# A change to a kernel

A Trainium2 kernel in Tile for eight cores. Each change is traced through the code before it is run; then its result is given, and at the end why.

## The inputs

From the reference program:

~~~python
kernel_name = 'mk_decoder_postln_d1_seqx_r4_e13aba'
~~~

The reference program's inputs, by name, type and shape, before any split over the cores:

~~~text
x: bfloat16 [32, 112, 256]
ctx_1024: bfloat16 [32, 375, 256]
L0_attn_Wq: bfloat16 [256, 256]
L0_attn_bq: bfloat16 [256]
L0_attn_Wk: bfloat16 [256, 256]
L0_attn_bk: bfloat16 [256]
L0_attn_Wv: bfloat16 [256, 256]
L0_attn_bv: bfloat16 [256]
L0_attn_Wo: bfloat16 [256, 256]
L0_attn_bo: bfloat16 [256]
L0_xattn_Wq: bfloat16 [256, 256]
L0_xattn_bq: bfloat16 [256]
L0_xattn_Wk: bfloat16 [256, 256]
L0_xattn_bk: bfloat16 [256]
L0_xattn_Wv: bfloat16 [256, 256]
L0_xattn_bv: bfloat16 [256]
L0_xattn_Wo: bfloat16 [256, 256]
L0_xattn_bo: bfloat16 [256]
L0_ffn_w_gate: bfloat16 [768, 256]
L0_ffn_w_up: bfloat16 [768, 256]
L0_ffn_w_down: bfloat16 [256, 768]
~~~

## The kernel

This version passes the check below. Parts that the changes do not touch are left out, as marked.

~~~python
import numpy as np
import ml_dtypes
from concourse import mybir
import concourse.bass as bass
F32 = mybir.dt.float32
BF = mybir.dt.bfloat16
I16 = mybir.dt.int16
AF = mybir.ActivationFunctionType
OP = mybir.AluOpType
AX = mybir.AxisListType
GROUPS = [list(range(8))]
ALL8 = ("core_a", "core_b", "hbm")
NB, L, S, D, H, DI = 4, 112, 375, 256, 16, 768
ST = 3
SP = S // ST
# ... lines 16 to 22 left out
        "L0_ffn_w_down": (None, ALL8),
    }
def _consts():
    slopes = (np.float32(1.0) / np.float32(2.0) ** (np.arange(H, dtype=np.float32) / np.float32(H))).astype(np.float32)
    kb = np.zeros((128, 4, L), np.float32)
    rel = (np.arange(L) - (L - 1)).astype(np.float64)
    for m in range(4):
        for g in range(4):
            rest = 4.0 * slopes[m * 4 + g].astype(np.float64) * rel
            for t in range(3):
                part = rest.astype(np.float32).astype(ml_dtypes.bfloat16).astype(np.float64)
                kb[32 * g + 16 + t, m] = part.astype(np.float32)
                rest = rest - part
    par = (np.arange(128) // 16) % 2
    mask = np.stack([par == 0, par == 1], 1).astype(np.float32)
    onesd = np.zeros((128, 3, 16), np.float32)
    onesd[:, 0] = 1.0
    onesd[:, 2] = 1.0
    ident = np.eye(128, dtype=np.float32)
    ia = np.zeros((128, L), np.float32)
    ia[:L] = np.eye(L)
    ia[L] = 1.0
# ... lines 45 to 51 stand in the diff
    g = lambda n: ins[n][tuple(slice(None) for _ in ins[n].shape)]
    c1_np, c2_np = _consts()
    c1_d = nc.inline_tensor(c1_np, name="c1_tab")
    c2_d = nc.inline_tensor(c2_np, name="c2_tab")
    w_loc = nc.dram_tensor("ffn_gu_loc", [128, 384], BF)
    w_all = nc.dram_tensor("ffn_gu_all", [8, 128, 384], BF)
    d_loc = nc.dram_tensor("ffn_d_loc", [96, 256], BF)
    d_all = nc.dram_tensor("ffn_d_all", [8, 96, 256], BF)
    from contextlib import ExitStack
    with ExitStack() as es:
        cp = es.enter_context(tc.tile_pool(name="cp", bufs=1))
        wk = es.enter_context(tc.tile_pool(name="wk", bufs=2))
        sm = es.enter_context(tc.tile_pool(name="sm", bufs=4))
        as_ = ExitStack()
        ap = as_.enter_context(tc.tile_pool(name="ap", bufs=1))
        aw = as_.enter_context(tc.tile_pool(name="aw", bufs=2))
        U32 = mybir.dt.uint32
        junk = ap.tile([128, 512], BF, name="junk")
        nc.vector.memset(junk[:].bitcast(U32), 0)
        wpad = ap.tile([128, 2, 2, H, 32], BF, name="wpad")
# ... lines 72 to 79 stand in the diff
        nc.gpsimd.memset(neghalf[:], -0.5)
        fw = ap.tile([128, 704], BF, name="fw")
        nc.gpsimd.memset(fw[:].bitcast(U32), 0)
        xs = cp.tile([L + 1, NB, D], BF, name="xs")
        nc.sync.dma_start(out=xs[:L], in_=g("x").rearrange("b p c -> p b c"))
        identb_t = cp.tile([128, 128], BF, name="identb")
        nc.scalar.dma_start(out=identb_t[:], in_=c1_d[:])
        identb = identb_t[:]
        def wload(eng, name):
            t = cp.tile([128, 2, D], BF, name="w_" + name)
            eng.dma_start(out=t[:], in_=g(name).rearrange("(k p) n -> p k n", p=128))
            return t
        wq_s = wload(nc.sync, "L0_attn_Wq")
        wk_s = wload(nc.scalar, "L0_attn_Wk")
        c2 = cp.tile([128, 48 + 4 * L + L + 2], BF, name="c2")
        nc.sync.dma_start(out=c2[:], in_=c2_d[:])
        onesd = c2[:, 0:48]
        kb = c2[:, 48:48 + 4 * L].rearrange("p (m j) -> p m j", m=4)
        ia = c2[:, 48 + 4 * L:48 + 5 * L]
        mask = c2[:, 48 + 5 * L:48 + 5 * L + 2]
        bqv = g("L0_attn_bq").rearrange("(m h d) -> h d m", m=4, h=4)
        for i in range(4):
            (nc.sync if i % 2 else nc.scalar).dma_start(out=bqp16[32 * i:32 * i + 16, :], in_=bqv[i])
        wv_s = wload(nc.scalar, "L0_attn_Wv")
        ctxs = ap.tile([SP, NB, ST, D], BF, name="ctxs")
        def ctx_load(b):
            nc.sync.dma_start(out=ctxs[:, b], in_=g("ctx_1024")[b].rearrange("(p t) c -> p t c", t=ST))
        ctx_load(0)
        wk_c = wload(nc.scalar, "L0_xattn_Wk")
        brow = cp.tile([128, 2, D], BF, name="brow")
        nc.gpsimd.dma_start(out=brow[:, 0], in_=g("L0_attn_bv").partition_broadcast(128))
        wv_c = wload(nc.scalar, "L0_xattn_Wv")
        ctx_load(1)
        bcol16 = cp.tile([128, 2], BF, name="bcol16")
        nc.gpsimd.dma_start(out=bcol16[:], in_=g("L0_xattn_bk").rearrange("(k p) -> p k", p=128))
        nc.gpsimd.dma_start(out=brow[:, 1], in_=g("L0_xattn_bv").partition_broadcast(128))
        nc.gpsimd.dma_start(out=xs[L:L + 1, :, :], in_=g("L0_attn_bo").unsqueeze(0).unsqueeze(0).to_broadcast([1, NB, D]))
        wo_s = wload(nc.sync, "L0_attn_Wo")
        wq_c = wload(nc.sync, "L0_xattn_Wq")
        ctx_load(2)
        wo_c = wload(nc.sync, "L0_xattn_Wo")
        ctx_load(3)
        x1 = cp.tile([L + 1, NB, D], BF, name="x1")
        nc.gpsimd.dma_start(out=x1[L:L + 1, :, :], in_=g("L0_xattn_bo").unsqueeze(0).unsqueeze(0).to_broadcast([1, NB, D]))
        nc.gpsimd.dma_start(out=fw[0:96, 0:256], in_=g("L0_ffn_w_gate"))
        nc.gpsimd.dma_start(out=fw[0:96, 256:512], in_=g("L0_ffn_w_up"))
        nc.gpsimd.dma_start(out=fw[:, 512:704].rearrange("p (k i) -> p k i", k=2), in_=g("L0_ffn_w_down").rearrange("(k p) i -> p k i", p=128))
        identf_t = cp.tile([128, 128], F32, name="identf")
        nc.gpsimd.tensor_copy(identf_t[:], identb)
        identf = identf_t[:]
        bqp = cp.tile([128, 4], F32, name="bqp")
        nc.vector.tensor_copy(bqp[:], bqp16[:])
        bcol = cp.tile([128, 2], F32, name="bcol")
        xT = ap.tile([128, 2, NB * L], BF, name="xT")
        ctxT = ap.tile([128, 2, NB, ST, SP], BF, name="ctxT")
        qT = ap.tile([128, 4, NB * L], BF, name="qT")
# ... lines 136 to 141 stand in the diff
        wg = cp.tile([128, 4, 8, 96], BF, name="wg")
        wd = cp.tile([128, 6, D], BF, name="wd")
        ps1 = ExitStack()
        pmm = ps1.enter_context(tc.tile_pool(name="pmm", bufs=4, space=bass.MemoryType.PSUM))
        psc = ps1.enter_context(tc.tile_pool(name="psc", bufs=2, space=bass.MemoryType.PSUM))
        def mm_tile(shape, dt=F32):
            return pmm.tile(shape, dt, name="mm", tag="mm")
# ... lines 149 to 202 stand in the diff
            ag = sm.tile([L, 2], F32, name="ag")
            nc.vector.bn_aggr(ag[:], st[:])
            ve = sm.tile([L, 1], F32, name="ve")
            nc.vector.tensor_scalar(ve[:], ag[:, 1:2], 1e-5, None, OP.add)
# ... lines 207 to 389 stand in the diff
        ones2 = cp.tile([2, 128], F32, name="ones2")
        nc.gpsimd.memset(ones2[:], 1.0 / QMAX)
        pf = es.enter_context(tc.tile_pool(name="pf", bufs=6, space=bass.MemoryType.PSUM, reuse_waits="tile"))
        pe = es.enter_context(tc.tile_pool(name="pe", bufs=2, space=bass.MemoryType.PSUM, reuse_waits="tile"))
        def gmax(mx, n, name, floor):
            P = mx.shape[0]
            tp = pe.tile([n, 128], F32, name="ex", tag="ex")
            nc.tensor.transpose(tp[:, :P], mx, identf[:P, :P])
            snd = cp.tile([n, 1], F32, name="snd_" + name)
            nc.vector.tensor_reduce(snd[:], tp[:, :P], AX.X, OP.max)
            rcv = cp.tile([n, 9], F32, name="rcv_" + name)
            if floor is None:
                nc.gpsimd.memset(rcv[:, 8:9], 1e-12 * QMAX)
            else:
                nc.vector.tensor_scalar(rcv[:, 8:9], floor[:n], 1e-12 * QMAX, None, OP.mult)
            with tc.collective(replica_groups=GROUPS, shared_outs=[rcv[:, 0:8]], sems=1) as cc:
                (rs_,) = cc.sems
                inc = cc.remote_dma_broadcast_einops(rcv[:, 0:8], snd[:], remote_sem=rs_, repeat="R p f -> S p (R f)")
                cc.wait_inc(rs_, inc, acquire=[rcv[:, 0:8]])
            sc = cp.tile([128, n], F32, name="s_" + name)
            if n == 1:
                bc = pe.tile([128, 9], F32, name="ex3", tag="ex")
                nc.tensor.matmul(bc[:], ones1[:], rcv[:], start=True, stop=True)
                nc.vector.tensor_reduce(sc[:], bc[:], AX.X, OP.max)
            else:
                dg = cp.tile([n, n, 9], F32, name="dg_" + name)
                nc.vector.tensor_tensor(dg[:], rcv[:].unsqueeze(1).to_broadcast([n, n, 9]), identf[:n, :n].unsqueeze(2).to_broadcast([n, n, 9]), OP.mult)
                bc = pe.tile([128, n, 9], F32, name="ex3", tag="ex")
                nc.tensor.matmul(bc[:].rearrange("p a r -> p (a r)"), ones2[:n], dg[:].rearrange("p a r -> p (a r)"), start=True, stop=True)
                nc.vector.tensor_reduce(sc[:], bc[:], AX.X, OP.max)
            inv = cp.tile([128, n], F32, name="i_" + name)
            nc.vector.reciprocal(inv[:], sc[:])
            return sc, inv
        N = NB * L
        mx1 = sm.tile([L, 1], F32, name="mx1")
        nc.vector.tensor_reduce(mx1[:], x2m[:], AX.X, OP.max)
        s1, i1_ = gmax(mx1[:], 1, "x", None)
        xqi = fp.tile([128, 2, N], I16, name="xqi")
        xqb = fp.tile([128, 2, N], BF, name="xqb")
        for k in range(2):
            nc.vector.tensor_scalar(xqi[:, k], x2T[:, k], i1_[:], None, OP.mult)
            nc.vector.tensor_scalar(xqb[:, k], xqi[:, k], s1[:], None, OP.mult)
        fj = fp.tile([128, 512], BF, name="fjunk")
        nc.gpsimd.memset(fj[:].bitcast(U32), 0)
        warm(7, fj, pf.tile([128, 512], F32, name="pt", tag="pt"))
        gu = [fp.tile([128, 6, N], BF, name="gate_b"), fp.tile([128, 6, N], BF, name="up_b")]
        m2 = fp.tile([128, 2, 6], F32, name="m2")
        for u in range(2):
            for j in range(6):
                pt = pf.tile([128, N], F32, name="pt", tag="pt")
                for k in range(2):
                    nc.tensor.matmul(pt[:], wg[:, 2 * k + u].rearrange("p r c -> p (r c)")[:, j * 128:(j + 1) * 128], xqb[:, k], start=k == 0, stop=k == 1)
                nc.scalar.copy(gu[u][:, j], pt[:])
                nc.vector.tensor_reduce(m2[:, u, j:j + 1], gu[u][:, j], AX.X, OP.max, apply_absolute_value=True)
        mx2 = sm.tile([128, 2], F32, name="mx2")
        nc.vector.tensor_reduce(mx2[:], m2[:], AX.X, OP.max)
        s2, i2_ = gmax(mx2[:], 2, "gu", None)
        gi = fp.tile([128, 6, N], I16, name="gi")
        ui = fp.tile([128, 6, N], I16, name="ui")
# ... lines 449 to 455 left out
        for j in range(0, 6, HB):
            nc.vector.tensor_scalar(fl(gi, j), fl(gu[0], j), i2_[:, 0:1], None, OP.mult)
            nc.scalar.activation(fl(sg, j), fl(gi, j), AF.Sigmoid, scale=s2[:, 0:1])
        for j in range(0, 6, HB):
            nc.vector.tensor_scalar(fl(ui, j), fl(gu[1], j), i2_[:, 1:2], None, OP.mult)
        t3 = fp.tile([128, 1], F32, name="t3")
        nc.vector.tensor_scalar(t3[:], s2[:, 0:1], 1.0 / 65536.0, None, OP.mult)
        t3r = fp.tile([128, 1], F32, name="t3r")
        nc.vector.reciprocal(t3r[:], t3[:])
        def absmax(src, j, dst, tag):
            n = HB * N
            a = fp.tile([128, n], I16, name="am_" + tag, tag="am", bufs=2)
            nc.vector.tensor_scalar(a[:], fl(src, j).bitcast(I16), 0x7FFF, None, OP.bitwise_and)
            v = a[:].bitcast(BF)
            lvl = 0
            while n > 224:
                n //= 2
                o_ = fp.tile([128, n], BF, name=f"am{lvl}_" + tag, tag=f"am{lvl}", bufs=2)
# ... lines 474 to 476 left out
            nc.vector.tensor_reduce(dst, v, AX.X, OP.max)
        for j in range(0, 6, HB):
            nc.vector.tensor_scalar(fl(si, j), fl(sg, j), 65536.0, 65535.0, OP.mult, OP.min)
            nc.vector.tensor_tensor(fl(g2, j), fl(si, j), fl(gi, j), OP.mult)
            absmax(g2, j, m3[:, j // HB:j // HB + 1], "g")
        mx3 = sm.tile([128, 1], F32, name="mx3")
        nc.vector.tensor_reduce(mx3[:], m3[:], AX.X, OP.max)
        s3, f3 = gmax(mx3[:], 1, "g2", t3r)
        g3 = fp.tile([128, 6, N], I16, name="g3")
# ... lines 486 to 497 left out
        s4u, f4 = gmax(mx4[:], 1, "o", t4r)
# ... lines 499 to 505 left out
        warm(7, fj, pf.tile([128, 512], F32, name="pt", tag="pt"))
        yb = fp.tile([L, NB, D], BF, name="yb")
        for b in range(NB):
            py = pf.tile([L, D], F32, name="py", tag="pt")
# ... lines 510 to 515 left out
        with tc.collective(replica_groups=GROUPS, shared_outs=[ya[:]], sems=1) as cc:
            (rs_,) = cc.sems
            inc = cc.remote_dma_broadcast_einops(ya[:], yb[:].rearrange("p b c -> p (b c)"), remote_sem=rs_, repeat="R p f -> S p R f")
            cc.wait_inc(rs_, inc, acquire=[ya[:]])
        ov = out.rearrange("(r b) p c -> p r b c", r=8)
        for r in range(8):
            eng = nc.sync if r % 2 == 0 else nc.scalar
            eng.dma_start(out=ov[:, r], in_=ya[:, r].rearrange("p (b c) -> p b c", b=NB))
~~~

## The check

Each version is built for the chip and then run in the instruction-level simulator with its race detector on. The run must end, and the outputs must be finite and agree with the reference within bounds. A version can fail by a data race, a semaphore race, a deadlock, NaN or inf, wrong values, a read of memory that it has not written, or a refusal by the build. The simulator fills memory that was never written with NaN and refuses most reads of bytes that still belong to an earlier tile. Tile gives a tile its slot at its first write; tiles of one tag take their slots in the order in which the code first writes them, while other ready work may be reordered; a deadlock over slots is found when the kernel is built.

## Change 1, to the kernel above

~~~diff
--- before.py
+++ after.py
@@ -45,7 +45,85 @@
     c1 = ident.astype(ml_dtypes.bfloat16)
     c2 = np.concatenate([onesd.reshape(128, 48), kb.reshape(128, 4 * L), ia, mask], 1).astype(ml_dtypes.bfloat16)
     return c1, c2
-ZPE = {(b, t) for b in range(4) for t in range(3) if t != 0}
+class Plan:
+    def __init__(self, slots):
+        self.tasks, self.slots = {}, slots
+    def add(self, name, eng, dur, fn, deps=(), alloc=None, uses=(), at=0, boost=0):
+        engs = eng if isinstance(eng, dict) else {eng: dur}
+        self.tasks[name] = dict(name=name, engs=engs, fn=fn, deps=list(deps), alloc=alloc, uses=list(uses), at=at, boost=boost)
+    def order(self):
+        T = self.tasks
+        owner = {t["alloc"][1]: n for n, t in T.items() if t["alloc"]}
+        users = {}
+        for n, t in T.items():
+            for u in t["uses"]:
+                t["deps"].append(owner[u])
+                users.setdefault(u, []).append(n)
+        succ = {n: [] for n in T}
+        for n, t in T.items():
+            for d in t["deps"]:
+                succ[d].append(n)
+        tail = {}
+        def path(n):
+            if n not in tail:
+                tail[n] = min(T[n]["engs"].values()) + max([150 + path(s) for s in succ[n]], default=0)
+            return tail[n]
+        for n in T:
+            path(n)
+        lat = lambda e: 200 if e == "PE" else 150
+        free, end, on, out = {}, {}, {}, []
+        slot_free = {p: [0] * k for p, k in self.slots.items()}
+        held = {}
+        left = {u: set(v) for u, v in users.items()}
+        todo = dict(T)
+        while todo:
+            best = None
+            for n, t in todo.items():
+                if any(d not in end for d in t["deps"]):
+                    continue
+                ready = max([t["at"]] + [end[d] + (0 if on[d] == "PE" and list(t["engs"]) == ["PE"] else lat(on[d])) for d in t["deps"]])
+                if t["alloc"]:
+                    sf = slot_free[t["alloc"][0]]
+                    if not sf:
+                        continue
+                    ready = max(ready, min(sf))
+                for e, d in t["engs"].items():
+                    st = max(ready, free.get(e, 0))
+                    key = (st - t["boost"] - min(400, 0), -tail[n])
+                    cand = (st, st + d, n, e)
+                    if best is None:
+                        best = (cand, tail[n] + t["boost"])
+                    else:
+                        (bs, be, bn, beng), bt = best
+                        if bn == n:
+                            if st + d < be:
+                                best = (cand, tail[n] + t["boost"])
+                        elif e == beng:
+                            hi, lo = (st, bs) if tail[n] + t["boost"] > bt else (bs, st)
+                            mine = tail[n] + t["boost"] > bt
+                            if (mine and st <= bs + 60) or (not mine and st + 60 < bs):
+                                best = (cand, tail[n] + t["boost"])
+                        elif st < bs:
+                            best = (cand, tail[n] + t["boost"])
+            assert best is not None, list(todo)
+            (st, en, n, e), _ = best
+            t = todo.pop(n)
+            free[e], end[n], on[n] = en, en, e
+            out.append((st, len(out), t, e))
+            if t["alloc"]:
+                p, tok = t["alloc"]
+                sf = slot_free[p]
+                sf.remove(min(sf))
+                held[tok] = p
+            for u in t["uses"]:
+                left[u].discard(n)
+                if not left[u]:
+                    slot_free[held[u]].append(max(end[x] for x in users[u]) + 180)
+        out.sort(key=lambda r: r[:2])
+        return out
+    def emit(self):
+        for _, _, t, e in self.order():
+            t["fn"](e)
 def kernel(tc, ins, outs):
     nc = tc.nc
     out = outs[0]
@@ -72,8 +150,8 @@
         nc.gpsimd.memset(wpad[:].rearrange("p a k h e -> p (a k h) e")[:, :, 16:32].bitcast(U32), 0)
         bqp16 = ap.tile([128, 4], BF, name="bqp16")
         nc.vector.memset(bqp16[:], 1.0)
-        vs = ap.tile([L, NB, 8, 3, 16], BF, name="vs")
-        nc.gpsimd.memset(vs[:].rearrange("p b a c d -> p (b a) c d")[:, :, 1].bitcast(U32), 0)
+        vs = ap.tile([L, NB, H, 17], BF, name="vs")
+        nc.gpsimd.memset(vs[:].rearrange("p b h d -> p (b h) d")[:, :, 16:17], 1.0)
         vcd = ap.tile([SP, NB, ST, 8, 3, 16], BF, name="vcd")
         nc.gpsimd.memset(vcd[:].rearrange("p b t a c d -> p (b t a) c d")[:, :, 1].bitcast(U32), 0)
         neghalf = cp.tile([128, 1], F32, name="neghalf")
@@ -136,6 +214,8 @@
         kT = ap.tile([128, 4, NB * L], BF, name="kT")
         kcT = ap.tile([128, 2, NB, ST, SP], BF, name="kcT")
         vc = ap.tile([SP, NB, ST, D], BF, name="vc")
+        rzs = ap.tile([L, NB, H], F32, name="rzs")
+        zc = ap.tile([SP, NB, ST, 2, 4, 2], F32, name="zc")
         x2 = cp.tile([L, NB, D], F32, name="x2")
         x2m = cp.tile([L, NB], F32, name="x2m")
         x2T = cp.tile([128, 2, NB * L], F32, name="x2T")
@@ -149,54 +229,277 @@
         def warm(n, src, pool_tile):
             for _ in range(n):
                 nc.tensor.matmul(pool_tile[:, :512], src[:, 0:128], src[:, 0:512], start=True, stop=True)
-        warm(5, junk, mm_tile([128, 512]))
+        PLAN = Plan({"mm": 4, "sc": 2})
+        add = PLAN.add
+        P_ = {}
+        W_ = {}
+        def mm(tok, shape, dt=F32):
+            P_[tok] = mm_tile(shape, dt)
+            return P_[tok]
+        def copy(e, dst, src_):
+            if e == "ACT":
+                nc.scalar.copy(dst, src_)
+            else:
+                nc.vector.tensor_copy(dst, src_)
+        mmul = nc.tensor.matmul
+        def t_warm(e):
+            warm(5, junk, mm("warm", [128, 512]))
+        add("warm", "PE", 2100, t_warm, alloc=("mm", "warm"))
+        add("warm_", "SP", 0, lambda e: None, uses=["warm"])
+        xsb, idb = xs, identb
         for k in range(2):
-            tp = mm_tile([128, NB * L], BF)
-            for b in range(NB):
-                nc.tensor.transpose(tp[:, b * L:(b + 1) * L], xs[:L, b, k * 128:(k + 1) * 128], identb[:L, :L])
-            if k == 0:
-                nc.vector.tensor_copy(xT[:, k], tp[:])
-            else:
-                nc.scalar.copy(xT[:, k], tp[:])
+            def f(e, k=k):
+                tp = mm(f"xt{k}", [128, NB * L], BF)
+                for b in range(NB):
+                    nc.tensor.transpose(tp[:, b * L:(b + 1) * L], xs[:L, b, k * 128:(k + 1) * 128], identb[:L, :L])
+            add(f"xt{k}", "PE", 500, f, alloc=("mm", f"xt{k}"), at=2400, deps=["warm"])
+            add(f"xT{k}", {"DVE": 300} if k == 0 else {"ACT": 424}, 0, lambda e, k=k: copy(e, xT[:, k], P_[f"xt{k}"][:]), uses=[f"xt{k}"], at=0 if k == 0 else 6600 - 424)
         for i, w in enumerate([wq_s, wk_s]):
-            nc.vector.tensor_copy(wpad[:, i, :, :, 0:16], w[:].rearrange("p k (h d) -> p k h d", h=H))
+            add(f"wpad{i}", "DVE", 202, lambda e, i=i, w=w: nc.vector.tensor_copy(wpad[:, i, :, :, 0:16], w[:].rearrange("p k (h d) -> p k h d", h=H)), at=3700)
+        add("bqp", "DVE", 70, lambda e: nc.vector.tensor_copy(bqp[:], bqp16[:]), at=6000)
+        add("bcol", "DVE", 70, lambda e: nc.vector.tensor_copy(bcol[:], bcol16[:]), at=6000)
         for m in range(4):
-            pq = mm_tile([128, NB * L])
+            for i, nm in enumerate("qk"):
+                def f(e, m=m, i=i, nm=nm):
+                    p = mm(f"p{nm}{m}", [128, NB, L])
+                    for k in range(2):
+                        mmul(p[:].rearrange("p b j -> p (b j)"), wpad[:, i, k].rearrange("p h e -> p (h e)")[:, m * 128:(m + 1) * 128], xT[:, k], start=k == 0, stop=k == 1)
+                add(f"p{nm}{m}", "PE", 380, f, deps=["xT0", "xT1", f"wpad{i}"], alloc=("mm", f"p{nm}{m}"))
+            add(f"qT{m}", "ACT", 518, lambda e, m=m: nc.scalar.activation(qT[:, m], P_[f"pq{m}"][:].rearrange("p b j -> p (b j)"), AF.Identity, bias=bqp[:, m:m + 1], scale=1.0), deps=["bqp"], uses=[f"pq{m}"])
+            add(f"kT{m}", "DVE", 535, lambda e, m=m: nc.vector.tensor_tensor(kT[:, m].rearrange("p (b j) -> p b j", b=NB), P_[f"pk{m}"][:], kb[:, m].unsqueeze(1).to_broadcast([128, NB, L]), OP.add), uses=[f"pk{m}"])
+        def vsl(t, h):
+            v = t.rearrange("p a c d -> p a (c d)")
+            return v[:, h // 2, 16 * (h % 2):16 * (h % 2) + 32]
+        sp16 = lambda a: a.rearrange("p (h d) -> p h d", h=H)
+        sp4 = lambda a: a.rearrange("p (a c d) -> p a c d", a=8, c=2)
+        def add_ln(pre, py_tok, b, dst, deps_dst):
+            def f1(e):
+                W_[pre + "st"] = sm.tile([L, 6], F32, name="st")
+                nc.vector.bn_stats(W_[pre + "st"][:], P_[py_tok][:])
+            def f2(e):
+                W_[pre + "ag"] = sm.tile([L, 2], F32, name="ag")
+                nc.vector.bn_aggr(W_[pre + "ag"][:], W_[pre + "st"][:])
+            def f3(e):
+                W_[pre + "ve"] = sm.tile([L, 1], F32, name="ve")
+                nc.vector.tensor_scalar(W_[pre + "ve"][:], W_[pre + "ag"][:, 1:2], 1e-5, None, OP.add)
+            def f4(e):
+                W_[pre + "rs"] = sm.tile([L, 1], F32, name="rs")
+                nc.gpsimd.tensor_tensor(W_[pre + "rs"][:], W_[pre + "ve"][:], neghalf[:L], OP.pow)
+            def f5(e):
+                nc.vector.tensor_scalar(dst, P_[py_tok][:], W_[pre + "ag"][:, 0:1], W_[pre + "rs"][:], OP.subtract, OP.mult)
+            add(pre + "bn", "DVE", 331, f1, uses=[py_tok])
+            add(pre + "ag", "DVE", 75, f2, deps=[pre + "bn"])
+            add(pre + "ve", "DVE", 69, f3, deps=[pre + "ag"])
+            add(pre + "rs", "POOL", 505, f4, deps=[pre + "ve"])
+            add(pre + "ln", "DVE", 452, f5, deps=[pre + "rs"] + deps_dst, uses=[py_tok])
+        e_s, e_c, qc = {}, {}, {}
+        for b in range(NB):
+            bs = slice(b * L, (b + 1) * L)
+            def f(e, b=b, bs=bs):
+                pv = mm(f"pv{b}", [L, D])
+                for k in range(2):
+                    mmul(pv[:], xT[:, k, bs], wv_s[:, k], start=k == 0, stop=k == 1)
+            add(f"pv{b}", "PE", 220, f, deps=["xT0", "xT1"], alloc=("mm", f"pv{b}"), at=6500)
+            add(f"vs{b}", "DVE", 335, lambda e, b=b: nc.vector.tensor_tensor(vs[:, b, :, 0:16], sp16(P_[f"pv{b}"][:]), sp16(brow[:L, 0]), OP.add), uses=[f"pv{b}"], at=6500)
+            for gp in range(2):
+                def f(e, b=b, gp=gp, bs=bs):
+                    sp = psc.tile([128, 2, 512], F32, name="sc", tag="sc")
+                    P_[f"ss{b}{gp}"] = sp
+                    for m in range(4):
+                        for gg in range(2):
+                            r = 32 * (gp * 2 + gg)
+                            mmul(sp[:L, gg, m * L:(m + 1) * L], kT[r:r + 32, m, bs], qT[r:r + 32, m, bs], start=True, stop=True)
+                def fe(e, b=b, gp=gp):
+                    if b not in e_s:
+                        e_s[b] = ap.tile([L, 4, 4, L], BF, name=f"e_s{b}")
+                    nc.scalar.activation(e_s[b][:, gp * 2:gp * 2 + 2].rearrange("p g m q -> p g (m q)"), P_[f"ss{b}{gp}"][:L, :, :4 * L], AF.Exp, scale=0.25)
+                add(f"ss{b}{gp}", "PE", 330, f, deps=[f"qT{m}" for m in range(4)] + [f"kT{m}" for m in range(4)], alloc=("sc", f"ss{b}{gp}"))
+                add(f"se{b}{gp}", "ACT", 798, fe, uses=[f"ss{b}{gp}"])
+            def f(e, b=b):
+                uz = mm(f"uz{b}", [L, H, 17])
+                for h in range(H):
+                    mmul(uz[:, h], e_s[b][:, h % 4, h // 4], vs[:, b, h], start=True, stop=True)
+            add(f"uz{b}", "PE", 1000, f, deps=[f"se{b}0", f"se{b}1", f"vs{b}"], alloc=("mm", f"uz{b}"))
+            add(f"rs{b}", "DVE", 169, lambda e, b=b: nc.vector.reciprocal(rzs[:, b], P_[f"uz{b}"][:, :, 16]), uses=[f"uz{b}"])
+            def f(e, b=b):
+                W_[f"an{b}"] = aw.tile([L, H, 16], BF, name="an", bufs=3)
+                nc.vector.tensor_tensor(W_[f"an{b}"][:], P_[f"uz{b}"][:, :, 0:16], rzs[:, b].unsqueeze(2).to_broadcast([L, H, 16]), OP.mult)
+            add(f"an{b}", "DVE", 330, f, deps=[f"rs{b}"], uses=[f"uz{b}"])
+            def f(e, b=b):
+                tp = mm(f"at_{b}", [128, 2, L], BF)
+                an = W_[f"an{b}"][:].rearrange("p h d -> p (h d)")
+                for k in range(2):
+                    nc.tensor.transpose(tp[:, k], an[:, k * 128:(k + 1) * 128], identb[:L, :L])
+            add(f"at_{b}", "PE", 110, f, deps=[f"an{b}"], alloc=("mm", f"at_{b}"))
+            def f(e, b=b):
+                W_[f"at{b}"] = aw.tile([128, 2, L], BF, name="at", bufs=3)
+                copy(e, W_[f"at{b}"][:], P_[f"at_{b}"][:])
+            add(f"at{b}", {"DVE": 181, "ACT": 260}, 0, f, uses=[f"at_{b}"])
+            def f(e, b=b):
+                py = mm(f"py{b}", [L, D])
+                for k in range(2):
+                    mmul(py[:], W_[f"at{b}"][:, k], wo_s[:, k], start=k == 0, stop=False)
+                mmul(py[:], ia[:L + 1], xs[:, b], start=False, stop=True)
+            add(f"py{b}", "PE", 330, f, deps=[f"at{b}"], alloc=("mm", f"py{b}"))
+            add_ln(f"s{b}", f"py{b}", b, x1[:L, b], [])
+            def f(e, b=b):
+                tp = mm(f"x1t{b}", [128, 2, L], BF)
+                for k in range(2):
+                    nc.tensor.transpose(tp[:, k], x1[:L, b, k * 128:(k + 1) * 128], identb[:L, :L])
+            add(f"x1t{b}", "PE", 110, f, deps=[f"s{b}ln"], alloc=("mm", f"x1t{b}"))
+            def f(e, b=b):
+                W_[f"x1T{b}"] = aw.tile([128, 2, L], BF, name="x1T", bufs=3)
+                copy(e, W_[f"x1T{b}"][:], P_[f"x1t{b}"][:])
+            add(f"x1T{b}", {"DVE": 181, "ACT": 260}, 0, f, uses=[f"x1t{b}"])
+            def f(e, b=b):
+                pq = mm(f"pc{b}", [128, 2, L])
+                for m in range(2):
+                    for k in range(2):
+                        mmul(pq[:, m], wq_c[:, k, m * 128:(m + 1) * 128], W_[f"x1T{b}"][:, k], start=k == 0, stop=k == 1)
+            add(f"pc{b}", "PE", 200, f, deps=[f"x1T{b}"], alloc=("mm", f"pc{b}"))
+            def f(e, b=b):
+                q = ap.tile([128, 2, 2, L], BF, name=f"qc{b}")
+                nc.vector.tensor_tensor(q[:], P_[f"pc{b}"][:].unsqueeze(2).to_broadcast([128, 2, 2, L]), mask.unsqueeze(1).unsqueeze(3).to_broadcast([128, 2, 2, L]), OP.mult)
+                qc[b] = q
+            add(f"qc{b}", "DVE", 535, f, uses=[f"pc{b}"])
+            t0 = [7500, 8500, 10500, 12000][b]
             for k in range(2):
-                nc.tensor.matmul(pq[:], wpad[:, 0, k].rearrange("p h e -> p (h e)")[:, m * 128:(m + 1) * 128], xT[:, k], start=k == 0, stop=k == 1)
-            nc.scalar.activation(qT[:, m], pq[:], AF.Identity, bias=bqp[:, m:m + 1], scale=1.0)
-            pk = mm_tile([128, NB, L])
+                def f(e, b=b, k=k):
+                    tp = mm(f"ct{b}{k}", [128, ST, 128], BF)
+                    for t in range(ST):
+                        nc.tensor.transpose(tp[:, t, :SP], ctxs[:, b, t, k * 128:(k + 1) * 128], identb[:SP, :SP])
+                add(f"ct{b}{k}", "PE", 170, f, alloc=("mm", f"ct{b}{k}"), at=t0, deps=["xt0"])
+                add(f"cT{b}{k}", {"DVE": 260, "ACT": 363}, 0, lambda e, b=b, k=k: copy(e, ctxT[:, k, b], P_[f"ct{b}{k}"][:, :, :SP]), uses=[f"ct{b}{k}"])
+            for m in range(2):
+                def f(e, b=b, m=m):
+                    pk = mm(f"ck{b}{m}", [128, ST * SP])
+                    for k in range(2):
+                        mmul(pk[:], wk_c[:, k, m * 128:(m + 1) * 128], ctxT[:, k, b].rearrange("p t s -> p (t s)"), start=k == 0, stop=k == 1)
+                def fk(e, b=b, m=m):
+                    dst, src_ = kcT[:, m, b].rearrange("p t s -> p (t s)"), P_[f"ck{b}{m}"][:]
+                    if e == "ACT":
+                        nc.scalar.activation(dst, src_, AF.Identity, bias=bcol[:, m:m + 1], scale=1.0)
+                    else:
+                        nc.vector.tensor_scalar(dst, src_, bcol[:, m:m + 1], None, OP.add)
+                add(f"ck{b}{m}", "PE", 320, f, deps=[f"cT{b}0", f"cT{b}1"], alloc=("mm", f"ck{b}{m}"))
+                add(f"kc{b}{m}", {"ACT": 457, "DVE": 516}, 0, fk, deps=["bcol"], uses=[f"ck{b}{m}"])
+            for t in range(ST):
+                def f(e, b=b, t=t):
+                    pv = mm(f"cv{b}{t}", [SP, D])
+                    for k in range(2):
+                        mmul(pv[:], ctxT[:, k, b, t], wv_c[:, k], start=k == 0, stop=k == 1)
+                add(f"cv{b}{t}", "PE", 220, f, deps=[f"cT{b}0", f"cT{b}1"], alloc=("mm", f"cv{b}{t}"))
+                add(f"vc{b}{t}", "DVE", 335, lambda e, b=b, t=t: nc.vector.tensor_tensor(vc[:, b, t], P_[f"cv{b}{t}"][:], brow[:SP, 1], OP.add), uses=[f"cv{b}{t}"])
+            for t in range(ST):
+                for gp in range(2):
+                    def f(e, b=b, t=t, gp=gp):
+                        sp = psc.tile([128, 2, 512], F32, name="sc", tag="sc")
+                        P_[f"cs{b}{t}{gp}"] = sp
+                        for m in range(2):
+                            for gg in range(2):
+                                r = 32 * (gp * 2 + gg)
+                                mmul(sp[:SP, gg, m * 2 * L:(m + 1) * 2 * L], kcT[r:r + 32, m, b, t], qc[b][r:r + 32, m].rearrange("p a l -> p (a l)"), start=True, stop=True)
+                    def fe(e, b=b, t=t, gp=gp):
+                        if b not in e_c:
+                            e_c[b] = ap.tile([SP, ST, 4, 2, 2, L], BF, name=f"e_c{b}")
+                        nc.scalar.activation(e_c[b][:, t, gp * 2:gp * 2 + 2].rearrange("p g m a l -> p g (m a l)"), P_[f"cs{b}{t}{gp}"][:SP, :, :4 * L], AF.Exp, scale=0.25)
+                    add(f"cs{b}{t}{gp}", "PE", 330, f, deps=[f"qc{b}", f"kc{b}0", f"kc{b}1"], alloc=("sc", f"cs{b}{t}{gp}"))
+                    add(f"ce{b}{t}{gp}", "ACT", 798, fe, uses=[f"cs{b}{t}{gp}"])
+                def f(e, b=b, t=t):
+                    pz = mm(f"cz{b}{t}", [128, H, 14])
+                    ev = e_c[b][:, t].rearrange("p g m a l -> p (g m a) l")
+                    for c in range(8):
+                        mmul(pz[:], identb[:SP, :], ev[:, :, c * 14:(c + 1) * 14], start=c == 0, stop=c == 7)
+                add(f"cz{b}{t}", "PE", 760, f, deps=[f"ce{b}{t}0", f"ce{b}{t}1"], alloc=("mm", f"cz{b}{t}"))
+                def f(e, b=b, t=t):
+                    nc.vector.tensor_reduce(zc[:, b, t].rearrange("p m g a -> p g m a"), P_[f"cz{b}{t}"][:SP].rearrange("p (g m a) j -> p g m a j", g=4, m=2), AX.X, OP.add)
+                add(f"zr{b}{t}", "DVE", 298, f, uses=[f"cz{b}{t}"])
+                def f(e, b=b, t=t):
+                    W_[f"rz{b}{t}"] = aw.tile([SP, H], F32, name="rzc", bufs=3)
+                    nc.vector.reciprocal(W_[f"rz{b}{t}"][:], zc[:, b, t].rearrange("p m g a -> p (m g a)"))
+                add(f"rz{b}{t}", "DVE", 169, f, deps=[f"zr{b}{t}"])
+                def f(e, b=b, t=t):
+                    r4 = W_[f"rz{b}{t}"][:].rearrange("p (a c) -> p a c", c=2).unsqueeze(3).to_broadcast([SP, 8, 2, 16])
+                    nc.gpsimd.tensor_tensor(vcd[:, b, t, :, 0:3:2, :], vc[:, b, t].rearrange("p (a c d) -> p a c d", a=8, c=2), r4, OP.mult)
+                add(f"vd{b}{t}", "POOL", 569, f, deps=[f"rz{b}{t}", f"vc{b}{t}"])
+            def f(e, b=b):
+                u = mm(f"cu{b}", [128, 2, L])
+                for m in range(2):
+                    for gg in range(4):
+                        i = 0
+                        for t in range(ST):
+                            for p2 in range(2):
+                                mmul(u[32 * gg:32 * gg + 32, m], vsl(vcd[:, b, t], m * 8 + gg * 2 + p2), e_c[b][:, t, gg, m, p2], start=i == 0, stop=i == 5, tile_position=(0, 32 * gg))
+                                i += 1
+            add(f"cu{b}", "PE", 620, f, deps=[f"vd{b}{t}" for t in range(ST)], alloc=("mm", f"cu{b}"))
+            def f(e, b=b):
+                W_[f"ca{b}"] = aw.tile([128, 2, L], BF, name="atc", bufs=3)
+                copy(e, W_[f"ca{b}"][:], P_[f"cu{b}"][:])
+            add(f"ca{b}", {"DVE": 181, "ACT": 260}, 0, f, uses=[f"cu{b}"])
+            def f(e, b=b):
+                py = mm(f"cy{b}", [L, D])
+                for k in range(2):
+                    mmul(py[:], W_[f"ca{b}"][:, k], wo_c[:, k], start=k == 0, stop=False)
+                mmul(py[:], ia[:L + 1], x1[:, b], start=False, stop=True)
+            add(f"cy{b}", "PE", 330, f, deps=[f"ca{b}"], alloc=("mm", f"cy{b}"))
+            add_ln(f"c{b}", f"cy{b}", b, x2[:, b], [])
+            add(f"xm{b}", "DVE", 331, lambda e, b=b: nc.vector.tensor_reduce(x2m[:, b:b + 1], x2[:, b], AX.X, OP.max, apply_absolute_value=True), deps=[f"c{b}ln"])
+            def f(e, b=b):
+                tp = mm(f"x2t{b}", [128, 2, L])
+                for k in range(2):
+                    nc.tensor.transpose(tp[:, k], x2[:, b, k * 128:(k + 1) * 128], identf[:L, :L])
+            add(f"x2t{b}", "PE", 400, f, deps=[f"c{b}ln"], alloc=("mm", f"x2t{b}"))
+            add(f"x2T{b}", {"ACT": 260, "DVE": 300}, 0, lambda e, b=b, bs=bs: copy(e, x2T[:, :, bs], P_[f"x2t{b}"][:]), uses=[f"x2t{b}"])
+        fwv = fw[:].rearrange("p (n e) -> p n e", e=32)
+        am = ap.tile([128, 22], F32, name="am")
+        ws = ap.tile([128, 22], F32, name="ws")
+        wi = ap.tile([128, 22], F32, name="wi")
+        wqi = ap.tile([128, 22, 32], I16, name="wqi")
+        wdq = ap.tile([128, 22, 32], BF, name="wdq")
+        gup = ap.tile([128, 2, 2, 96], BF, name="gup")
+        dnp = ap.tile([96, 2, 128], BF, name="dnp")
+        wdf = wdq[:].rearrange("p n e -> p (n e)")
+        add("am", "DVE", 802, lambda e: nc.vector.tensor_reduce(am[:], fwv, AX.X, OP.max, apply_absolute_value=True), at=13000)
+        add("ws", "DVE", 80, lambda e: nc.vector.tensor_scalar(ws[:], am[:], 1.0 / 7.0, 1e-12, OP.mult, OP.max), deps=["am"])
+        add("wi", "DVE", 206, lambda e: nc.vector.reciprocal(wi[:], ws[:]), deps=["ws"])
+        bc3 = lambda a: a.unsqueeze(2).to_broadcast([128, 22, 32])
+        add("wqi", "POOL", 1315, lambda e: nc.gpsimd.tensor_tensor(wqi[:], fwv, bc3(wi[:]), OP.mult), deps=["wi"])
+        add("wdq", "POOL", 1315, lambda e: nc.gpsimd.tensor_tensor(wdq[:], wqi[:], bc3(ws[:]), OP.mult), deps=["wqi"])
+        def f(e):
+            tpw = mm("tpw", [128, 2, 2, 96], BF)
             for k in range(2):
-                nc.tensor.matmul(pk[:].rearrange("p b j -> p (b j)"), wpad[:, 1, k].rearrange("p h e -> p (h e)")[:, m * 128:(m + 1) * 128], xT[:, k], start=k == 0, stop=k == 1)
-            nc.vector.tensor_tensor(kT[:, m].rearrange("p (b j) -> p b j", b=NB), pk[:], kb[:, m].unsqueeze(1).to_broadcast([128, NB, L]), OP.add)
-        def self_v(b):
-            pv = mm_tile([L, D])
+                for u in range(2):
+                    nc.tensor.transpose(tpw[:, k, u], wdf[0:96, u * 256 + k * 128:u * 256 + (k + 1) * 128], identb[:96, :96])
+        add("tpw", "PE", 200, f, deps=["wdq"], alloc=("mm", "tpw"))
+        add("gup", {"DVE": 270, "ACT": 380}, 0, lambda e: copy(e, gup[:], P_["tpw"][:]), uses=["tpw"])
+        def f(e):
+            tpd = mm("tpd", [96, 2, 128], BF)
             for k in range(2):
-                nc.tensor.matmul(pv[:], xT[:, k, b * L:(b + 1) * L], wv_s[:, k], start=k == 0, stop=k == 1)
-            sp4 = lambda a: a.rearrange("p (a c d) -> p a c d", a=8, c=2)
-            nc.vector.tensor_tensor(vs[:, b, :, 0:3:2, :], sp4(pv[:]), sp4(brow[:L, 0]), OP.add)
-        def ctx_prep(b):
-            for k in range(2):
-                tp = mm_tile([128, ST, 128], BF)
-                for t in range(ST):
-                    nc.tensor.transpose(tp[:, t, :SP], ctxs[:, b, t, k * 128:(k + 1) * 128], identb[:SP, :SP])
-                if b < 2 and k == 1:
-                    nc.scalar.copy(ctxT[:, k, b], tp[:, :, :SP])
-                else:
-                    nc.vector.tensor_copy(ctxT[:, k, b], tp[:, :, :SP])
-            for m in range(2):
-                pk = mm_tile([128, ST * SP])
-                for k in range(2):
-                    nc.tensor.matmul(pk[:], wk_c[:, k, m * 128:(m + 1) * 128], ctxT[:, k, b].rearrange("p t s -> p (t s)"), start=k == 0, stop=k == 1)
-                if m == 0 or b < 1:
-                    nc.scalar.activation(kcT[:, m, b].rearrange("p t s -> p (t s)"), pk[:], AF.Identity, bias=bcol[:, m:m + 1], scale=1.0)
-                else:
-                    nc.vector.tensor_scalar(kcT[:, m, b].rearrange("p t s -> p (t s)"), pk[:], bcol[:, m:m + 1], None, OP.add)
-            for t in range(ST):
-                pv = mm_tile([SP, D])
-                for k in range(2):
-                    nc.tensor.matmul(pv[:], ctxT[:, k, b, t], wv_c[:, k], start=k == 0, stop=k == 1)
-                nc.vector.tensor_tensor(vc[:, b, t], pv[:], brow[:SP, 1], OP.add)
+                nc.tensor.transpose(tpd[:, k], wdf[:, 512 + k * 96:512 + (k + 1) * 96], identb)
+        add("tpd", "PE", 120, f, deps=["wdq"], alloc=("mm", "tpd"))
+        add("dnp", {"DVE": 200, "ACT": 280}, 0, lambda e: copy(e, dnp[:], P_["tpd"][:]), uses=["tpd"])
+        def f(e):
+            nc.sync.dma_start(out=w_loc[:], in_=gup[:].rearrange("p k u c -> p (k u c)"))
+            nc.sync.dma_start(out=d_loc[:], in_=dnp[:].rearrange("p k c -> p (k c)"))
+        add("wst", "SP", 1200, f, deps=["gup", "dnp"])
+        def f(e):
+            with tc.collective(replica_groups=GROUPS, shared_outs=[w_all[:], d_all[:]], sems=1) as cc:
+                (recv,) = cc.sems
+                i1 = cc.remote_dma_broadcast_einops(w_all[:].flatten(), w_loc[:].flatten(), remote_sem=recv, repeat="R c -> S (R c)")
+                i2 = cc.remote_dma_broadcast_einops(d_all[:].flatten(), d_loc[:].flatten(), remote_sem=recv, repeat="R c -> S (R c)")
+                cc.wait_inc(recv, i1 + i2, acquire=[w_all[:], d_all[:]])
+        add("wbc", "POOL", 600, f, deps=["wst", "wst_"])
+        add("wst_", "DMA", 2500, lambda e: None, deps=["wst"])
+        def f(e):
+            for k4 in range(4):
+                nc.sync.dma_start(out=wg[:, k4], in_=w_all[:, :, k4 * 96:(k4 + 1) * 96].rearrange("r p c -> p r c"))
+            nc.sync.dma_start(out=wd[:], in_=d_all[:].rearrange("r i n -> (r i) n").rearrange("(j p) n -> p j n", p=128))
+        add("wld", "SP", 3000, f, deps=["wbc"])
+        ET = mybir.EngineType
+        with tc.manual_schedule(engines={ET.PE, ET.Activation, ET.DVE, ET.Pool}):
+            PLAN.emit()
+        ps1.close()
+        as_.close()
         def layernorm(h, dst):
             st = sm.tile([L, 6], F32, name="st")
             nc.vector.bn_stats(st[:], h)
@@ -207,183 +510,6 @@
             rs = sm.tile([L, 1], F32, name="rs")
             nc.gpsimd.tensor_tensor(rs[:], ve[:], neghalf[:L], OP.pow)
             nc.vector.tensor_scalar(dst, h, ag[:, 0:1], rs[:], OP.subtract, OP.mult)
-        qc = {}
-        es_t = {}
-        def self_scores(b):
-            e = aw.tile([L, 4, 4, L], BF, name="e_s")
-            for gp in range(2):
-                sp = psc.tile([128, 2, 512], F32, name="sc", tag="sc")
-                for m in range(4):
-                    for gg in range(2):
-                        r = 32 * (gp * 2 + gg)
-                        nc.tensor.matmul(sp[:L, gg, m * L:(m + 1) * L], kT[r:r + 32, m, b * L:(b + 1) * L], qT[r:r + 32, m, b * L:(b + 1) * L], start=True, stop=True)
-                nc.scalar.activation(e[:, gp * 2:gp * 2 + 2].rearrange("p g m q -> p g (m q)"), sp[:L, :, :4 * L], AF.Exp, scale=0.25)
-            es_t[b] = e
-        def vsl(t, h):
-            v = t.rearrange("p a c d -> p a (c d)")
-            return v[:, h // 2, 16 * (h % 2):16 * (h % 2) + 32]
-        def self_out(b):
-            e = es_t[b]
-            uz = mm_tile([128, 2, 2, L])
-            for half in range(2):
-                for kind in range(2):
-                    for cg in range(4):
-                        for p2 in range(2):
-                            h = half * 8 + cg * 2 + p2
-                            w = vsl(vs[:, b], h) if kind == 0 else onesd[:L, 16 * p2:16 * p2 + 32]
-                            nc.tensor.matmul(uz[32 * cg:32 * cg + 32, half, kind], w, e[:, h % 4, h // 4], start=p2 == 0, stop=p2 == 1, tile_position=(0, 32 * cg))
-            rz = aw.tile([128, 2, L], F32, name="rz")
-            nc.vector.reciprocal(rz[:], uz[:, :, 1])
-            at = aw.tile([128, 2, L], BF, name="at")
-            nc.vector.tensor_tensor(at[:], uz[:, :, 0], rz[:], OP.mult)
-            py = mm_tile([L, D])
-            for k in range(2):
-                nc.tensor.matmul(py[:], at[:, k], wo_s[:, k], start=k == 0, stop=False)
-            nc.tensor.matmul(py[:], ia[:L + 1], xs[:, b], start=False, stop=True)
-            layernorm(py[:], x1[:L, b])
-            tp = mm_tile([128, 2, L], BF)
-            for k in range(2):
-                nc.tensor.transpose(tp[:, k], x1[:L, b, k * 128:(k + 1) * 128], identb[:L, :L])
-            x1T = aw.tile([128, 2, L], BF, name="x1T")
-            nc.vector.tensor_copy(x1T[:], tp[:])
-            pq = mm_tile([128, 2, L])
-            for m in range(2):
-                for k in range(2):
-                    nc.tensor.matmul(pq[:, m], wq_c[:, k, m * 128:(m + 1) * 128], x1T[:, k], start=k == 0, stop=k == 1)
-            q = ap.tile([128, 2, 2, L], BF, name=f"qc{b}")
-            nc.vector.tensor_tensor(q[:], pq[:].unsqueeze(2).to_broadcast([128, 2, 2, L]), mask.unsqueeze(1).unsqueeze(3).to_broadcast([128, 2, 2, L]), OP.mult)
-            qc[b] = q
-        ec_t = {}
-        def cross_scores(b, t):
-            if t == 0:
-                ec_t[b] = aw.tile([SP, ST, 4, 2, 2, L], BF, name="e_c")
-            e = ec_t[b]
-            for gp in range(2):
-                sp = psc.tile([128, 2, 512], F32, name="sc", tag="sc")
-                for m in range(2):
-                    for gg in range(2):
-                        r = 32 * (gp * 2 + gg)
-                        nc.tensor.matmul(sp[:SP, gg, m * 2 * L:(m + 1) * 2 * L], kcT[r:r + 32, m, b, t], qc[b][r:r + 32, m].rearrange("p a l -> p (a l)"), start=True, stop=True)
-                nc.scalar.activation(e[:, t, gp * 2:gp * 2 + 2].rearrange("p g m a l -> p g (m a l)"), sp[:SP, :, :4 * L], AF.Exp, scale=0.25)
-        def cross_z(b, t):
-            ev = ec_t[b][:, t].rearrange("p g m a l -> p (g m a) l")
-            z = aw.tile([SP, 2, 4, 2], F32, name="z")
-            zv = z[:].rearrange("p m g a -> p g m a")
-            if (b, t) in ZPE:
-                pz = mm_tile([128, H, 14])
-                for c in range(8):
-                    nc.tensor.matmul(pz[:], identb[:SP, :], ev[:, :, c * 14:(c + 1) * 14], start=c == 0, stop=c == 7)
-                nc.vector.tensor_reduce(zv, pz[:SP].rearrange("p (g m a) j -> p g m a j", g=4, m=2), AX.X, OP.add)
-            else:
-                z1 = aw.tile([SP, H, 56], BF, name="z1")
-                nc.vector.tensor_tensor(z1[:], ev[:, :, 0:56], ev[:, :, 56:112], OP.add)
-                z2 = aw.tile([SP, H, 28], BF, name="z2")
-                nc.vector.tensor_tensor(z2[:], z1[:, :, 0:28], z1[:, :, 28:56], OP.add)
-                z3 = aw.tile([SP, H, 14], BF, name="z3")
-                nc.vector.tensor_tensor(z3[:], z2[:, :, 0:14], z2[:, :, 14:28], OP.add)
-                nc.vector.tensor_reduce(zv, z3[:].rearrange("p (g m a) j -> p g m a j", g=4, m=2), AX.X, OP.add)
-            rz = aw.tile([SP, H], F32, name="rzc")
-            nc.vector.reciprocal(rz[:], z[:].rearrange("p m g a -> p (m g a)"))
-            r4 = rz[:].rearrange("p (a c) -> p a c", c=2).unsqueeze(3).to_broadcast([SP, 8, 2, 16])
-            nc.gpsimd.tensor_tensor(vcd[:, b, t, :, 0:3:2, :], vc[:, b, t].rearrange("p (a c d) -> p a c d", a=8, c=2), r4, OP.mult)
-        def cross_out(b):
-            e = ec_t[b]
-            u = mm_tile([128, 2, L])
-            for m in range(2):
-                for gg in range(4):
-                    i = 0
-                    for t in range(ST):
-                        for p2 in range(2):
-                            nc.tensor.matmul(u[32 * gg:32 * gg + 32, m], vsl(vcd[:, b, t], m * 8 + gg * 2 + p2), e[:, t, gg, m, p2], start=i == 0, stop=i == 5, tile_position=(0, 32 * gg))
-                            i += 1
-            at = aw.tile([128, 2, L], BF, name="atc")
-            nc.vector.tensor_copy(at[:], u[:])
-            py = mm_tile([L, D])
-            for k in range(2):
-                nc.tensor.matmul(py[:], at[:, k], wo_c[:, k], start=k == 0, stop=False)
-            nc.tensor.matmul(py[:], ia[:L + 1], x1[:, b], start=False, stop=True)
-            layernorm(py[:], x2[:, b])
-            nc.vector.tensor_reduce(x2m[:, b:b + 1], x2[:, b], AX.X, OP.max, apply_absolute_value=True)
-            tp = mm_tile([128, 2, L])
-            for k in range(2):
-                nc.tensor.transpose(tp[:, k], x2[:, b, k * 128:(k + 1) * 128], identf[:L, :L])
-            nc.scalar.copy(x2T[:, :, b * L:(b + 1) * L], tp[:])
-        def ffn_weights():
-            fwv = fw[:].rearrange("p (n e) -> p n e", e=32)
-            am = ap.tile([128, 22], F32, name="am")
-            nc.vector.tensor_reduce(am[:], fwv, AX.X, OP.max, apply_absolute_value=True)
-            ws = ap.tile([128, 22], F32, name="ws")
-            nc.vector.tensor_scalar(ws[:], am[:], 1.0 / 7.0, 1e-12, OP.mult, OP.max)
-            wi = ap.tile([128, 22], F32, name="wi")
-            nc.vector.reciprocal(wi[:], ws[:])
-            wqi = ap.tile([128, 22, 32], I16, name="wqi")
-            nc.gpsimd.tensor_tensor(wqi[:], fwv, wi[:].unsqueeze(2).to_broadcast([128, 22, 32]), OP.mult)
-            wdq = ap.tile([128, 22, 32], BF, name="wdq")
-            nc.gpsimd.tensor_tensor(wdq[:], wqi[:], ws[:].unsqueeze(2).to_broadcast([128, 22, 32]), OP.mult)
-            wdf = wdq[:].rearrange("p n e -> p (n e)")
-            gup = ap.tile([128, 2, 2, 96], BF, name="gup")
-            tpw = mm_tile([128, 2, 2, 96], BF)
-            for k in range(2):
-                for u in range(2):
-                    nc.tensor.transpose(tpw[:, k, u], wdf[0:96, u * 256 + k * 128:u * 256 + (k + 1) * 128], identb[:96, :96])
-            nc.vector.tensor_copy(gup[:], tpw[:])
-            dnp = ap.tile([96, 2, 128], BF, name="dnp")
-            tpd = mm_tile([96, 2, 128], BF)
-            for k in range(2):
-                nc.tensor.transpose(tpd[:, k], wdf[:, 512 + k * 96:512 + (k + 1) * 96], identb)
-            nc.vector.tensor_copy(dnp[:], tpd[:])
-            nc.sync.dma_start(out=w_loc[:], in_=gup[:].rearrange("p k u c -> p (k u c)"))
-            nc.sync.dma_start(out=d_loc[:], in_=dnp[:].rearrange("p k c -> p (k c)"))
-            with tc.collective(replica_groups=GROUPS, shared_outs=[w_all[:], d_all[:]], sems=1) as cc:
-                (recv,) = cc.sems
-                i1 = cc.remote_dma_broadcast_einops(w_all[:].flatten(), w_loc[:].flatten(), remote_sem=recv, repeat="R c -> S (R c)")
-                i2 = cc.remote_dma_broadcast_einops(d_all[:].flatten(), d_loc[:].flatten(), remote_sem=recv, repeat="R c -> S (R c)")
-                cc.wait_inc(recv, i1 + i2, acquire=[w_all[:], d_all[:]])
-            for k4 in range(4):
-                nc.sync.dma_start(out=wg[:, k4], in_=w_all[:, :, k4 * 96:(k4 + 1) * 96].rearrange("r p c -> p r c"))
-            nc.sync.dma_start(out=wd[:], in_=d_all[:].rearrange("r i n -> (r i) n").rearrange("(j p) n -> p j n", p=128))
-        self_scores(0)
-        self_v(0)
-        self_v(1)
-        nc.vector.tensor_copy(bcol[:], bcol16[:])
-        ctx_prep(0)
-        self_scores(1)
-        self_out(0)
-        self_v(2)
-        self_scores(2)
-        ctx_prep(1)
-        self_out(1)
-        cross_scores(0, 0)
-        self_v(3)
-        self_scores(3)
-        cross_scores(0, 1)
-        self_out(2)
-        cross_z(0, 0)
-        cross_scores(0, 2)
-        ctx_prep(2)
-        cross_z(0, 1)
-        cross_scores(1, 0)
-        self_out(3)
-        cross_z(0, 2)
-        cross_scores(1, 1)
-        cross_out(0)
-        cross_z(1, 0)
-        cross_scores(1, 2)
-        ctx_prep(3)
-        cross_z(1, 1)
-        ffn_weights()
-        for b in range(2, 4):
-            cross_scores(b, 0)
-            cross_z(b - 1, 2)
-            cross_scores(b, 1)
-            cross_out(b - 1)
-            cross_z(b, 0)
-            cross_scores(b, 2)
-            cross_z(b, 1)
-        cross_z(3, 2)
-        cross_out(3)
-        ps1.close()
-        as_.close()
         fp = es.enter_context(tc.tile_pool(name="fp", bufs=1, reuse_waits="tile"))
         ones1 = cp.tile([1, 128], F32, name="ones1")
         nc.gpsimd.memset(ones1[:], 1.0 / QMAX)
~~~

### Trace

1. Hunks in order.
 - `ZPE` goes; class `Plan` arrives (host-side Python that orders closures).
 - `vs` becomes `[L, NB, H, 17]` with column 16 set to 1.0.
 - `rzs` and `zc` are added in `ap`.
 - The attention and FFN-weight code becomes tasks. They use PSUM tags `mm` (4 slots of one bank) and `sc` (2 slots of two banks), per-batch `e_s{b}`/`e_c{b}` in `ap`, and `aw` tiles with `bufs=3`. They are emitted under `tc.manual_schedule` for PE, Activation, DVE and Pool.
 - Self-attention output is computed query-major with a ones column, then transposed.
 - The old helper functions and call sequence go.

2. Names. Is every dependency a task? `uses` maps through `owner`, and every used token (`warm`, `xt0`, `pq0`, `at_0`, `cu0`, `tpw`) has an `alloc`. The plain deps `bqp`, `bcol`, `wpad{i}`, `s{b}ln`, `wst_` are all added. Colliding names would overwrite a task silently: `rs0` against `s0rs`, `at0` against `at_0`, `x1t0` against `xt1`, `c0rs` against `cs000` all differ. Loop variables are bound as defaults (`b=b, t=t, gp=gp`), and `dst` and `py_tok` are parameters of `add_ln`. `ZPE` has no printed reader left.

3. Does emission order respect dependencies? `ready` is at least `end[d]`, so `st` is no earlier than the end of each producer. `out.sort(key=lambda r: r[:2])` breaks equal times by the order of choosing, and a producer is always chosen first. So each `W_`, `P_`, `qc` and `e_c` entry exists when a consumer closure runs.

4. Can `assert best is not None` fire? That needs four `mm` holders whose users need another `mm`. Users: `qT` (needs `bqp`), `kT`, `vs`, `rs`/`an`, `at`, `bn` to `ln` (vector and Pool only), `kc` (needs `bcol`), `vc`, `zr`, `ca`, `gup`, `dnp`. None needs an allocation. For `sc`, the users are `se` and `ce`, which only write SBUF. It cannot fire.

5. Do the emitted orders exceed four live `mm` tiles? All allocations sit on PE, whose `free` time only grows. An allocation removes `min(sf)` and starts at or after it, and that value is the last user's end plus 180. So the users of the slot it takes sort earlier. First trip: `warm` holds one slot until `warm_`; then `xt0`, `xt1`; a fifth holder waits for a release. Releases are out of allocation order (`cz` may outlive `pv`), but slots come from a free pool. PSUM space is 4 + 2·2 = 8 banks, and the largest `mm` tile is 512 fp32. `uz` is 16·17·4 = 1088 bytes, inside one bank.

6. Self output arithmetic. `mmul(uz[:, h], e_s[b][:, h % 4, h // 4], vs[:, b, h], start=True, stop=True)` has a stationary operand of [112 keys, 112 queries] and a moving operand of [112, 17]. Scores used rows `32*(gp*2+gg)` of block m, which is head 4m+g, so g = h%4 and m = h//4 agree: h=0 gives (0,0), h=6 gives (2,1), h=15 gives (3,3). Do sixteen `start=True` matmuls in one bank destroy each other? The Trainium skill's PSUM page says first_mm clears bits, not data, and each group here is one matmul, so nothing later accumulates. Finite values remain.

7. Is the denominator written? `nc.gpsimd.memset(... [:, :, 16:17], 1.0)` writes column 16, and `vs[:, b, :, 0:16]` gets values plus bias. All 17 columns of all 112 rows are written. Reciprocal reads `uz[:, :, 16]`, a [112,16] view, into `rzs[:, b]`. `an` multiplies one PSUM input by one SBUF broadcast, which is legal on VectorE. The 34-byte head pitch is a multiple of the bf16 size.

8. Transposing `an`: columns 128k..128k+127 are heads 8k..8k+7 in order, matching `wo_s` loaded as `(k p)`. The bf16 transpose outputs have unit step and 112 columns, even, starting at 0 and 224 bytes, so pairs fall on aligned words. `copy` evacuates on either engine; the PSUM reads are legal.

9. Cross path. `cz` uses `identb[:SP, :]` for all (b,t), already the path for t≠0. `zr` writes `zc[:, b, t]` permuted to g, m, a, and `rz` reads it as (m g a), which is 4m+2g'+a'-style flat head order as before. GpSimd reads only SBUF (`vc`, `rzc`). `cu` waits for three `vd`; its `e_c` reads follow `ce` through `cz`. `x2t` follows `c{b}ln`.

10. SBUF. `e_s` is 4·3584 and `e_c` 4·10752 bytes, 57344 in all, against 28672 before. The other `ap` tiles come to about 60 KiB, `cp` roughly 35 KiB, `aw` a few KiB. That is far under about 208 KiB. `fp` opens after `as_.close()` as before.

11. `sm` tags (`bufs=4`). Does `ag` run out? `ag` lives from `ag` to `ln`, during which its `py` or `cy` holds an `mm` slot. At most four such tiles exist, so four buffers suffice on every order.

12. `aw` tags (`bufs=3`) are not modelled by `Plan`. Could a fourth `rz` be emitted before the first `vd`? A DVE `rz` would then wait on a Pool `vd` emitted later, and it would be a cycle if that `vd` needs a `vc` behind the same `rz`. Each (b,t) takes two `ce` on ACT, 1596 ns, so four `rz` normally span about 4800 ns. The longest Pool block is `wqi` plus `wdq`, 2·1315 + 150 = 2780 ns, and `vd` is 569. The blocked window covers about two extra `rz`.

13. Could `vc` lag instead? `cv` has a lower tail (855 plus that of `vd`) than `cz` or `cs`. But the first `cs` waits for batch 0's whole self chain, while ACT spends 798 ns on each of eight `se`; PE has gaps there, and `ct` begins at 7500 to 12000. `cv` for early batches fits in those gaps. A full hand run of the order is not feasible, so a small chance of a cycle stays.

14. `an`, `at`, `x1T`, `atc` have only four instances each. A fourth before the first's reader would need all batches level. Ties in `tail` go to the first-inserted batch, and batches are staggered by `se`. `cy` has a low tail, but its predecessor `ca` is spaced by three `ce` pairs.

15. Collective. `wst` follows `gup` and `dnp`, `wbc` follows `wst`, `wld` follows `wbc`. The sends precede the wait on each core and all cores share one order, so no cross-core cycle appears. The increments summed are `i1 + i2`, as before. `bqp` is copied twice on DVE with the same value, harmless.

16. Weighing: no wrong layout, unwritten read, illegal operand or unbounded PSUM slot was found. The riskiest new access is the ones column read through `uz[:, :, 16]`, closed by the `memset` of `[:, :, 16:17]`. The remaining risk is a deadlock over `rzc` slots in the fixed order, judged unlikely by the ACT pacing. A pass is expected.

Verdict before the run: it passes the check (chance of passing: 73 in 100).

### Result

The version deadlocked.

~~~text
concourse.bass_interp.DeadlockException: Deadlock detected!
Tile x1T_578 (needed by I-579, InstTensorCopy from kernel.py::243) is waiting for a slot of tag 'x1T' (without tag= or offset=, a tile's tag is its name) of pool 'aw' (bufs=3); all of that tag's slots are held by x1T_546, x1T_559, x1T_569.
Tile mm_600 (needed by I-601, InstMatmult from kernel.py::358) is waiting for a slot of tag 'mm' (without tag= or offset=, a tile's tag is its name) of pool 'pmm' (bufs=4); all of that tag's slots are held by mm_572, mm_580, mm_588, mm_596.
If the tiles on a line above must be live at the same time, raise bufs= for their tag or give some of them another tag.
Core 0, ins I-587, InstTensorScalarPtr from kernel.py::383 deadlocked waiting for instruction I-579, InstTensorCopy from kernel.py::243 to start in instruction I-587
Core 0, ins I-595, InstTensorScalarPtr from kernel.py::383 deadlocked waiting for instruction I-587, InstTensorScalarPtr from kernel.py::383 to start in instruction I-595
Core 0, ins I-602, InstMatmult from kernel.py::358 deadlocked waiting for instruction I-601, InstMatmult from kernel.py::358 to start in instruction I-602
Core 0, ins I-603, InstMatmult from kernel.py::358 deadlocked waiting for instruction I-602, InstMatmult from kernel.py::358 to start in instruction I-603
Core 0, ins I-605, InstTensorScalarPtr from kernel.py::383 deadlocked waiting for instruction I-595, InstTensorScalarPtr from kernel.py::383 to start in instruction I-605
Core 0, ins I-608, InstMatmult from kernel.py::358 deadlocked waiting for instruction I-601, InstMatmult from /o
~~~

## Why change 1 failed

Another version passed the same check. Against the failing version (the hunks that bear on the fault; 5 others are left out):

~~~diff
--- before.py
+++ after.py
@@ -348,7 +351,7 @@
                     nc.tensor.transpose(tp[:, k], x1[:L, b, k * 128:(k + 1) * 128], identb[:L, :L])
             add(f"x1t{b}", "PE", 110, f, deps=[f"s{b}ln"], alloc=("mm", f"x1t{b}"))
             def f(e, b=b):
-                W_[f"x1T{b}"] = aw.tile([128, 2, L], BF, name="x1T", bufs=3)
+                W_[f"x1T{b}"] = aw.tile([128, 2, L], BF, name="x1T", bufs=4)
                 copy(e, W_[f"x1T{b}"][:], P_[f"x1t{b}"][:])
             add(f"x1T{b}", {"DVE": 181, "ACT": 260}, 0, f, uses=[f"x1t{b}"])
             def f(e, b=b):
@@ -415,7 +418,7 @@
                     nc.vector.tensor_reduce(zc[:, b, t].rearrange("p m g a -> p g m a"), P_[f"cz{b}{t}"][:SP].rearrange("p (g m a) j -> p g m a j", g=4, m=2), AX.X, OP.add)
                 add(f"zr{b}{t}", "DVE", 298, f, uses=[f"cz{b}{t}"])
                 def f(e, b=b, t=t):
-                    W_[f"rz{b}{t}"] = aw.tile([SP, H], F32, name="rzc", bufs=3)
+                    W_[f"rz{b}{t}"] = aw.tile([SP, H], F32, name="rzc", bufs=12)
                     nc.vector.reciprocal(W_[f"rz{b}{t}"][:], zc[:, b, t].rearrange("p m g a -> p (m g a)"))
                 add(f"rz{b}{t}", "DVE", 169, f, deps=[f"zr{b}{t}"])
                 def f(e, b=b, t=t):
~~~

`Plan({"mm": 4, "sc": 2})` counts only PSUM slots, but `x1T` also takes a slot, from `name="x1T", bufs=3`. The fixed order places the fourth batch's `x1T` copy, I-579, ahead of the reader that would free an earlier `x1T`. The three slots are held by x1T_546, x1T_559 and x1T_569.

Each is read by a `pc{b}` matmul, `mmul(pq[:, m], wq_c[...], W_[f"x1T{b}"][:, k], ...)`. I-601 is such a matmul, and it needs mm_600. All four `mm` slots are taken: likely mm_572 is the `x1t` transpose that I-579 must evacuate, and mm_580, mm_588 and mm_596 are `ck` results. The bias adds `nc.vector.tensor_scalar(dst, src_, bcol[...])`, I-587, I-595 and I-605, stand behind I-579 on DVE in a chain.

So I-579 waits for a `pc` matmul, I-601 waits for an `mm` slot, and those slots wait for I-579 and the copies behind it. `tc.manual_schedule` keeps the emitted order, so nothing can move ahead.

The deciding rule comes from the code and the message: a fixed order is safe only if every slot-limited tag it uses is respected. Raising `x1T` to `bufs=4` cures the cycle: there are four instances, so no `x1T` ever waits for a slot.

On a chip. The build stops while the instructions are being ordered, so no program exists and nothing reaches a chip.

The trace in hindsight. Step 14 went wrong: "A fourth before the first's reader would need all batches level", closed with "batches are staggered by `se`". The stagger was assumed without running the order. The first reader, `pc`, also needs an `mm` slot, so it can be put off on PE behind `ck` work while DVE moves on.

Step 5 proved `mm` safe only against `Plan`'s own model; once a DVE copy stalls on `aw`, the releases it counted on never come. Step 4's list of `mm` users leaves out `xT`, `cT`, `x1T`, `qc` and `x2T`, and its "None needs an allocation" holds only for the tags that `Plan` counts: `an`, `at`, `x1T` and `ca` each take an `aw` slot before they can free their `mm` tile.

Step 12 saw the missing model but followed only `rzc`. The passing version gives its twelve instances `bufs=12`, so that risk is gone there; it was not the fault reported. Tabulating `order()`, which is deterministic and fully printed, for `x1T3` against `pc0` to `pc2` would have shown the fault.

Step 9 misstates the flat head index: it is 8m+2g+a, as `m * 8 + gg * 2 + p2` reads it.

To carry over. When a kernel fixes its engine order with a planner of its own, list every tag with fewer buffers than instances and check that the planner counts it; for each one left out, prove that the reader of an old instance is emitted before the write that reuses its slot, including the other slots that reader needs.
